# A change to a kernel

A Trainium2 kernel in raw Bass. Each change is traced through the code before it is run; then its result is given, and at the end why.

## The kernel

This version passes the check below. Parts that the changes do not touch are left out, as marked.

~~~python
from contextlib import ExitStack
import concourse.bass as bass
from concourse import mybir
F32 = mybir.dt.float32
F32R = mybir.dt.float32r
ALU = mybir.AluOpType
ACT = mybir.ActivationFunctionType
AX_X = mybir.AxisListType.X
P = 128
GROUPS = 32
EPS = (1e-5, 1e-6)
BANK = 512
VECTORS = ("gamma", "beta", "bv", "bq", "bk", "bp")
WIDE = VECTORS[3:]
def two_attention_layers(nc, x, layers, vectors, out):
    IMAGES, N, C = x.shape
    LAYERS = len(layers)
    UNITS = IMAGES * LAYERS
    KC = C // P
    NB = N // P
    HALVES = N // BANK
    CHUNKS = UNITS * HALVES
    QB = BANK // P
    SQ = 32
    BLOCKS = BANK // SQ
    QUARTERS = P // SQ
    BY_PE = 2
    BY_KEYS = 5
    W_COPIES = 2 * QUARTERS
    PER_GROUP = C // GROUPS
    WX = C + 2
    VX = 2 * C + 2
    SCALE = C ** -0.5
    NV = len(VECTORS)
    NR = NB // 2
# ... lines 36 to 41 stand in the diff
    vectors_of_layer = vectors.rearrange("(a l v) c -> a l v c", a=1, v=NV)
    out_rows = out.rearrange("b (k p) c -> b p k c", k=NB)
    def tile_of(c, kb):
        return (c * NB + kb) % TILES
    def exp_of(c, kb):
        return (c * NB + kb) % P_TILES
    ring_order = [("t", 0, h, k) for h in range(HALVES) for k in range(KC)]
    ring_order += [("S", 0, kb) for kb in range(NB)]
    ring_order += [("V", 0, m) for m in range(NB)]
    ring_order += [("S", 1, kb) for kb in range(NB)]
    ring_order += [("O", 0, j) for j in range(QB)]
    ring_order += [("t", 1, 0, k) for k in range(KC)]
    for u in range(1, UNITS):
        ring_order += [("V", u, m) for m in range(NB)]
        ring_order += [("S", 2 * u, kb) for kb in range(NB)]
        ring_order += [("O", 2 * u - 1, j) for j in range(2)]
        ring_order += [("t", u, 1, k) for k in range(KC)]
# ... lines 59 to 71 stand in the diff
        def ps(name):
            return ctx.enter_context(nc.psum_tensor(name, [P, BANK], F32))
        def sem(name):
            return ctx.enter_context(nc.semaphore(name))
        ident = sb("ident", [P, P])
        group_mean = sb("group_mean", [P, P])
        minus_half = sb("minus_half", [P, KC])
        xnat = sb("xnat", [P, IMAGES, NB, C])
        vec_cols = sb("vec_cols", [P, KC, LAYERS * NV])
        A_hi = sb("A_hi", [P, LAYERS, KC, C], F32R)
        A_lo = sb("A_lo", [P, LAYERS, KC, C], F32R)
        Wx_hi = sb("Wx_hi", [P, LAYERS, KC, WX], F32R)
        Wx_lo = sb("Wx_lo", [P, LAYERS, KC, WX], F32R)
        U0, D0, NATT = 0, KC, KC + 1
# ... lines 86 to 91 stand in the diff
        t_hi = sb("t_hi", [P, KC, N], F32R)
        t_lo = sb("t_lo", [P, KC, N], F32R)
        V = [sb(f"V{i}", [P, NB, VX], F32R) for i in range(2)]
        w_row = sb("w_row", [P, NB])
        R = sb("R", [P, BANK])
        neg_max = sb("neg_max", [P, QB])
        neg_less = sb("neg_less", [P, QB])
        neg_shift = sb("neg_shift", [P, QB])
        folded = sb("folded", [P, 2, BLOCKS])
        w_query = sb("w_query", [2 * SQ, HALVES, BLOCKS])
# ... lines 102 to 104 left out
        bn = sb("bn", [P, KC, NR, 6])
# ... lines 106 to 118 left out
        with ExitStack() as early:
            w_raw = {(l, k): sb(f"w_{k}{l}", [P, KC, C], stack=early)
                     for l in range(LAYERS) for k in ("wq", "wk", "wv", "wp")}
            vec_rows = sb("vec_rows", [LAYERS * NV, C], stack=early)
            wide = sb("wide", [P, LAYERS, len(WIDE), C], stack=early)
            wqT = sb("wqT", [P, LAYERS, KC, C], stack=early)
            wkT_bk = sb("wkT_bk", [P, LAYERS, KC, C + 1], stack=early)
            wvT = sb("wvT", [P, LAYERS, KC, C], stack=early)
            products = sb("products", [P, LAYERS, NATT, C], stack=early)
        P_hi = sb("P_hi", [P, P_TILES, BANK], F32R)
        P_lo = sb("P_lo", [P, P_TILES, BANK], F32R)
        ring = [ps(f"ring{i}") for i in range(RING)]
        X = ps("X")
        Z = ps("Z")
        def bank_of(*tile):
# ... lines 134 to 139 stand in the diff
        po_const = sem("po_const")
        po_bk = sem("po_bk")
        po_resid = sem("po_resid")
        po_r0 = sem("po_r0")
        po_P = sem("po_P")
# ... lines 145 to 151 left out
        pe_xT = sem("pe_xT")
# ... lines 153 to 163 left out
        ac_xT = sem("ac_xT")
        ac_xn = sem("ac_xn")
# ... lines 166 to 169 left out
        ac_P = sem("ac_P")
        dv_ones = sem("dv_ones")
        dv_const = sem("dv_const")
        dv_vec = sem("dv_vec")
        dv_A = sem("dv_A")
# ... lines 175 to 180 stand in the diff
        dv_xl = sem("dv_xl")
        dv_t = sem("dv_t")
        dv_V = sem("dv_V")
        dv_R = sem("dv_R")
        dv_max = sem("dv_max")
# ... lines 186 to 190 left out
        dv_O = sem("dv_O")
        AGGR, DEV, DEV2, VARC, VARE, R0SQ, RERR, RSTD, GAIN, GMUL, SHIFT = range(1, 12)
        STAT = SHIFT
        def count_R(c, kb):
            return c * (NB - 1) + kb
        def wait_for_x_low(engine, v, quarters):
            if v < IMAGES:
                engine.wait_ge(dv_xl, v * TQ + quarters)
            else:
                engine.wait_ge(po_xl, (v - IMAGES) * TQ + quarters)
        block = ctx.enter_context(nc.Block())
        @block.sync
        def _(sp):
            def load_image(b):
                for r in range(NR):
                    sp.dma_start(xnat[:, b, 2 * r:2 * r + 2, :], x_rows[b, :, 2 * r:2 * r + 2, :]
                                 ).then_inc(ld_x[b][r], 16)
            def load_weights(l, names):
                for name in names:
                    sp.dma_start(w_raw[l, name][:], layers[l][name].rearrange("(k p) d -> p k d", p=P)
                                 ).then_inc(ld_w[l, name], 16)
            def load_wide(l):
                at = VECTORS.index(WIDE[0])
                sp.dma_start(wide[:, l], vectors_of_layer[:, l, at:at + len(WIDE), :].to_broadcast([P, len(WIDE), C])
                             ).then_inc(ld_wide[l], 16)
            load_weights(0, ("wq", "wk"))
            load_image(0)
            load_weights(0, ("wv", "wp"))
            load_weights(1, ("wq", "wk"))
# ... lines 220 to 226 stand in the diff
                    sp.dma_start(out_rows[u % IMAGES, :, i, :], xnat[:, u % IMAGES, i, :]).then_inc(stored, 16)
            sp.wait_ge(stored, 16 * IMAGES * NB)
        @block.gpsimd
        def _(pool):
            nc.gpsimd.memset(ident[:], 1.0).then_inc(po_const, 1)
            nc.gpsimd.memset(group_mean[:], 1.0 / PER_GROUP).then_inc(po_const, 1)
            pool.wait_ge(po_const, 2)
            nc.gpsimd.affine_select(out=ident[:], in_=ident[:], compare_op=ALU.is_equal, fill=0.0, base=0,
# ... lines 235 to 239 left out
            pool.wait_ge(po_const, 4)
            nc.gpsimd.affine_select(out=gv, in_=gv, compare_op=ALU.is_ge, fill=0.0, base=PER_GROUP - 1,
                                    pattern=[[PER_GROUP, P // PER_GROUP], [0, PER_GROUP]],
                                    channel_multiplier=-1).then_inc(po_const, 1)
            def power(v):
# ... lines 245 to 251 stand in the diff
                pool.wait_ge(ac_P, c * NB + kb + 1)
                nc.gpsimd.tensor_tensor(P_lo[:, exp_of(c, kb), :], S[:, tile_of(c, kb), :],
                                        P_hi[:, exp_of(c, kb), :].bitcast(F32), ALU.subtract).then_inc(po_P, 1)
            def values_of_queries(u):
                pool.wait_ge(dv_V, (u + 1) * NB)
                if u > 1:
                    pool.wait_ge(dv_X, 4 * (u - 1))
                by_group = w_query[:, :, :].rearrange("p h (j g) -> p g h j", g=QUARTERS)
                pool.wait_ge(po_resid, (u + 1) * NB)
                for n in range(W_COPIES):
# ... lines 262 to 264 left out
                    nc.gpsimd.tensor_copy(by_group[to * SQ:(to + 1) * SQ, g],
                                          w_row[g * SQ:(g + 1) * SQ, :].rearrange("p (h j) -> p h j", j=QB)
                                          ).then_inc(po_w, 1)
                pool.wait_ge(po_w, u * W_COPIES)
            def x_low(v, q):
                h, k = divmod(q, KC)
                cols = slice(h * BANK, (h + 1) * BANK)
                pool.wait_ge(ac_xh, v * TQ + q + 1)
                nc.gpsimd.tensor_tensor(xn_lo[:, k, cols], xraw[:, k, cols], xn_hi[:, k, cols].bitcast(F32),
# ... lines 274 to 276 left out
            for l in range(LAYERS):
# ... lines 278 to 280 left out
            pool.wait_ge(dv_ob, 1)
            for u in range(UNITS):
# ... lines 283 to 290 left out
                if 0 < u < UNITS - 1:
                    power(u + 1)
                    for q in range(TQ):
                        x_low(u + 1, q)
                for kb in range(NB):
                    p_low(2 * u + 1, kb)
# ... lines 297 to 306 stand in the diff
                bank, dst = ((ring[4], wqT[:, l]), (ring[5], wkT_bk[:, l, :, 0:C]), (X, wvT[:, l]))[n]
                act.wait_ge(pe_wT, 3 * l + n + 1)
                nc.scalar.copy(dst, bank[:, :].rearrange("p (k c) -> p k c", k=KC)).then_inc(ac_wT, 1)
            def A_high(l, k):
                bank = ring[4 * l + k]
# ... lines 312 to 315 left out
            def Wx_high(l, k):
                bank = ring[2 + k][:, 0:C] if l == 0 else X[:, k * C:(k + 1) * C]
                act.wait_ge(pe_Wx, KC * l + (k + 1 if l == 0 else KC))
                nc.scalar.copy(Wx_hi[:, l, k, 0:C], bank).then_inc(ac_Wx, 1)
            def normalise(v, q):
                h, k = divmod(q, KC)
                act.wait_ge(dv_stat, v * STAT + SHIFT)
                cols = slice(h * BANK, (h + 1) * BANK)
                nc.scalar.activation(xraw[:, k, cols], xraw[:, k, cols], ACT.Identity, bias=shift[:, k:k + 1],
                                     scale=gain[:, k:k + 1]).then_inc(ac_xn, 1)
            def xn_high(v, q):
# ... lines 327 to 344 stand in the diff
            weight_transposed(0, 2)
            weight_transposed(1, 0)
            Wx_high(0, 0)
            Wx_high(0, 1)
            weight_transposed(1, 1)
            weight_transposed(1, 2)
            xn_high(0, 0)
            xn_high(0, 1)
            for k in range(KC):
                A_high(1, k)
            xn_high(0, 2)
            xn_high(0, 3)
            def t_high(u, h, k):
                act.wait_ge(pe_t, u * TQ + h * KC + k + 1)
                nc.scalar.activation(t_hi[:, k, h * BANK:(h + 1) * BANK], bank_of("t", u, h, k)[:], ACT.Identity,
                                     bias=att[:, u // IMAGES, U0 + k:U0 + k + 1]).then_inc(ac_t, 1)
            def v_high(u, m):
                if u >= 2:
                    act.wait_ge(pe_O, 2 * (u - 1) * QB)
# ... lines 364 to 370 left out
            def exponentials(c, kb):
                if c > 1:
                    act.wait_ge(pe_O, (c - 1) * QB)
# ... lines 374 to 377 left out
            for h in range(HALVES):
                for k in range(KC):
                    t_high(0, h, k)
            for k in range(KC):
# ... lines 382 to 389 stand in the diff
                score_copy(1, kb)
                if kb:
                    exponentials(0, kb - 1)
            exponentials(0, NB - 1)
            for q in range(TQ):
                normalise(1, q)
                if q:
                    xn_high(1, q - 1)
                if q == 2:
                    exponentials(1, 0)
            xn_high(1, TQ - 1)
            for kb in range(1, 6):
                if kb == 5:
                    t_high(1, 0, 0)
                exponentials(1, kb)
            t_high(1, 0, 1)
            for u in range(1, UNITS):
                before, first, second = 2 * u - 1, 2 * u, 2 * u + 1
                more = u < UNITS - 1
                for m in range(NB):
                    v_high(u, m)
                    if m in (2, 5):
# ... lines 412 to 439 stand in the diff
        @block.vector
        def _(dve):
            nc.vector.memset(R[:, 0:P], 1.0).then_inc(dv_ones, 1)
            nc.vector.memset(minus_half[:], -0.5)
            for v in V:
                nc.vector.memset(v[:, :, C:C + 2].bitcast(F32), 1.0)
            for l in range(LAYERS):
                nc.vector.memset(eps[:, l:l + 1], EPS[l])
                for wx in (Wx_hi, Wx_lo):
                    last = nc.vector.memset(wx[:, l, :, C + 1:WX].bitcast(F32), 0.0)
# ... lines 450 to 456 stand in the diff
            def A_low(l, k):
                bank = ring[4 * l + k]
                dve.wait_ge(ac_A, KC * l + k + 1)
                nc.vector.scalar_tensor_tensor(A_lo[:, l, k, :], bank[:, 0:C], SCALE,
# ... lines 461 to 464 left out
            def Wx_low(l, k):
                bank = ring[2 + k][:, 0:C] if l == 0 else X[:, k * C:(k + 1) * C]
# ... lines 467 to 475 left out
            def output_bias(l):
                dve.wait_ge(ld_wide[l], 16)
                dve.wait_ge(pe_ob, LAYERS)
                nc.vector.tensor_tensor(out_bias[:, l, :], Z[:, l * C:(l + 1) * C], wide[:, l, WIDE.index("bp"), :],
                                        ALU.add).then_inc(dv_ob, 1)
            def channel_statistics(v):
                dve.wait_ge(dv_bn, v * NR + NR)
                for k in range(KC):
                    last = nc.vector.bn_aggr(mv[:, k, :], bn[:, k, :, :].rearrange("p b s -> p (b s)"))
                last.then_inc(dv_stat, 1)
            def group_deviation(v):
                at = v * STAT
                dve.wait_ge(pe_gm, v + 1)
                nc.vector.tensor_copy(gmean[:], Z[:, C:C + KC])
                dve.wait_ge(dv_stat, at + AGGR)
                nc.vector.tensor_tensor(dev[:], mv[:, :, 0], Z[:, C:C + KC], ALU.subtract).then_inc(dv_stat, 1)
                dve.wait_ge(dv_stat, at + DEV)
                nc.vector.tensor_tensor(dev2[:], dev[:], dev[:], ALU.mult).then_inc(dv_stat, 1)
                dve.wait_ge(dv_stat, at + DEV2)
                nc.vector.tensor_tensor(var_c[:], dev2[:], mv[:, :, 1], ALU.add).then_inc(dv_stat, 1)
            def variance(v):
                dve.wait_ge(pe_gv, v + 1)
                nc.vector.tensor_scalar(var_e[:], Z[:, C:C + KC], eps[:, v // IMAGES:v // IMAGES + 1], None, ALU.add
                                        ).then_inc(dv_stat, 1)
            def affine_map(v):
                at = v * STAT
                gamma, beta = (vec_cols[:, :, (v // IMAGES) * NV + n] for n in range(2))
                dve.wait_ge(po_r0, v + 1)
                nc.vector.tensor_tensor(r0sq[:], r0[:], r0[:], ALU.mult).then_inc(dv_stat, 1)
                dve.wait_ge(dv_stat, at + R0SQ)
                nc.vector.scalar_tensor_tensor(r_err[:], r0sq[:], -0.5, var_e[:], ALU.mult, ALU.mult
                                               ).then_inc(dv_stat, 1)
                dve.wait_ge(dv_stat, at + RERR)
                nc.vector.scalar_tensor_tensor(rstd[:], r_err[:], 1.5, r0[:], ALU.add, ALU.mult).then_inc(dv_stat, 1)
                dve.wait_ge(dv_stat, at + RSTD)
                nc.vector.tensor_tensor(gain[:], rstd[:], gamma, ALU.mult).then_inc(dv_stat, 1)
                dve.wait_ge(dv_stat, at + GAIN)
                nc.vector.tensor_tensor(gain_mean[:], gain[:], gmean[:], ALU.mult).then_inc(dv_stat, 1)
                dve.wait_ge(dv_stat, at + GMUL)
                nc.vector.tensor_tensor(shift[:], beta, gain_mean[:], ALU.subtract).then_inc(dv_stat, 1)
            def normalise(v, quarters=range(TQ)):
                dve.wait_ge(dv_stat, v * STAT + SHIFT)
                for q in quarters:
                    h, k = divmod(q, KC)
                    cols = slice(h * BANK, (h + 1) * BANK)
                    nc.vector.tensor_scalar(xraw[:, k, cols], xraw[:, k, cols], gain[:, k:k + 1], shift[:, k:k + 1],
                                            ALU.mult, ALU.add).then_inc(dv_xn, 1)
            def xn_low(v, q):
                h, k = divmod(q, KC)
                cols = slice(h * BANK, (h + 1) * BANK)
                dve.wait_ge(ac_xh, v * TQ + q + 1)
                nc.vector.tensor_tensor(xn_lo[:, k, cols], xraw[:, k, cols], xn_hi[:, k, cols].bitcast(F32),
                                        ALU.subtract).then_inc(dv_xl, 1)
            dve.wait_ge(pe_vec, 1)
            nc.vector.tensor_copy(vec_cols[:], X[:, 0:KC * LAYERS * NV].rearrange("p (k r) -> p k r", k=KC)
                                  ).then_inc(dv_vec, 1)
            for r in range(NR):
# ... lines 533 to 536 left out
            variance(0)
            A_low(0, 1)
            affine_map(0)
            normalise(0, range(0, 2))
# ... lines 541 to 544 left out
            normalise(0, range(2, 4))
# ... lines 546 to 549 left out
            def t_low(u, h, k):
                dve.wait_ge(ac_t, u * TQ + h * KC + k + 1)
                cols = slice(h * BANK, (h + 1) * BANK)
                nc.vector.scalar_tensor_tensor(t_lo[:, k, cols], bank_of("t", u, h, k)[:],
                                               att[:, u // IMAGES, U0 + k:U0 + k + 1],
                                               t_hi[:, k, cols].bitcast(F32), ALU.add, ALU.subtract).then_inc(dv_t, 1)
            def v_low(u, m):
# ... lines 557 to 560 left out
                nc.vector.tensor_scalar(w_row[:, m:m + 1], bank[:, C:C + 1], att[:, u // IMAGES, D0:D0 + 1], None,
                                        ALU.add).then_inc(dv_V, 1)
            def running_max(c, kb):
                dve.wait_ge(ac_S, c * NB + kb + 1)
                if kb > 1:
                    dve.wait_ge(dv_R, count_R(c, kb - 1))
                earlier = R[:] if kb > 1 else S[:, tile_of(c, 0), :]
                nc.vector.tensor_tensor(R[:], bank_of("S", c, kb)[:], earlier, ALU.max).then_inc(dv_R, 1)
            def query_maxima(c):
                dve.wait_ge(pe_R, c + 1)
                nc.vector.tensor_reduce(neg_max[:], X[:, :].rearrange("p (j n) -> p j n", j=QB), AX_X, ALU.max,
                                        negate=True).then_inc(dv_max, 1)
            def query_shift(c):
                dve.wait_ge(dv_V, c // 2 * NB + (c % 2 + 1) * QB)
                w = w_row[:, (c % 2) * QB:(c % 2 + 1) * QB]
                dve.wait_ge(dv_max, c + 1)
# ... lines 577 to 583 stand in the diff
                dve.wait_ge(dv_fold, 7 * n + 1)
# ... lines 585 to 590 stand in the diff
                nc.vector.tensor_tensor(folded[0:half, 1, :], at[0][0:half], folded[0:half, 0, :], ALU.min
                                        ).then_inc(dv_fold, 1)
                dve.wait_ge(dv_fold, 7 * n + 4)
                nc.vector.tensor_copy(at[1][0:quarter], folded[quarter:half, 1, :])
                nc.vector.tensor_copy(at[1][quarter:half], folded[0:quarter, 1, :]).then_inc(dv_fold, 1)
                dve.wait_ge(dv_fold, 7 * n + 5)
                nc.vector.tensor_tensor(at[2][0:half], at[1][0:half], folded[0:half, 1, :], ALU.min
                                        ).then_inc(dv_fold, 1)
                w = w_query[:, c % 2, :]
                dve.wait_ge(po_w, c // 2 * W_COPIES)
                dve.wait_ge(dv_fold, 7 * n + 6)
                nc.vector.tensor_tensor(at[3][0:half], at[2][0:half], w, ALU.subtract).then_inc(dv_fold, 1)
                dve.wait_ge(dv_fold, 7 * n + 7)
                nc.vector.tensor_tensor(spread[0:half, :], at[3][0:half], w, ALU.add)
                nc.vector.tensor_tensor(spread[half:P, :], at[3][0:half], w, ALU.add).then_inc(dv_X, 1)
                dve.wait_ge(dv_X, 2 * n + 1)
                nc.vector.transpose(X[:], spread[:, :, None].to_broadcast([P, BLOCKS, SQ])).then_inc(dv_X, 1)
# ... lines 608 to 614 left out
            def output(c, j):
                n, bank = c * QB + j, bank_of("O", c, j)
                inv = row_inv[:, n % 2:n % 2 + 1]
                dve.wait_ge(pe_O, n + 1)
                nc.vector.reciprocal(inv, bank[:, C:C + 1]).then_inc(dv_inv, 1)
                dve.wait_ge(po_resid, n + 1)
                dve.wait_ge(dv_inv, n + 1)
                rows = xnat[:, (c // 2) % IMAGES, (c % 2) * QB + j, :]
                nc.vector.scalar_tensor_tensor(rows, bank[:, 0:C], inv, rows, ALU.mult, ALU.add).then_inc(dv_O, 1)
            for k in range(KC):
                t_low(0, 0, k)
# ... lines 626 to 628 left out
            for k in range(KC):
                t_low(0, 1, k)
            for l in range(LAYERS):
# ... lines 632 to 636 left out
            for kb in range(1, NB):
                running_max(0, kb)
                if kb <= NR:
                    statistics_of(1, kb - 1)
                if kb == NR:
                    channel_statistics(1)
            group_deviation(1)
            for m in range(QB):
# ... lines 645 to 648 left out
            variance(1)
            for m in range(QB, NB):
                v_low(0, m)
            shifted(0, 0)
            affine_map(1)
            shifted(0, 1)
            for kb in range(1, NB):
                running_max(1, kb)
# ... lines 657 to 666 left out
            for q in range(2, TQ):
# ... lines 668 to 670 left out
            for j in range(QB):
                output(0, j)
                if j in (1, 3):
                    t_low(1, 0, j // 2)
            for u in range(1, UNITS):
                before, first, second = 2 * u - 1, 2 * u, 2 * u + 1
                more = u < UNITS - 1
                for m in range(NB):
                    v_low(u, m)
                    if u > 1 and m in (1, 4):
# ... lines 681 to 687 stand in the diff
                for kb in range(4):
                    shifted(first, kb)
                output(before, 1)
                shifted(first, 4)
                t_low(u, 1, 0)
                shifted(first, 5)
                t_low(u, 1, 1)
# ... lines 695 to 724 stand in the diff
                if not more:
                    shifted(second, 2)
                    shifted(second, 3)
# ... lines 728 to 740 stand in the diff
                    output(first, 2)
                    output(first, 3)
            for j in range(QB):
                output(CHUNKS - 1, j)
        @block.tensor
        def _(pe):
            def transpose_weight(l, n):
                name, bank = (("wq", ring[4]), ("wk", ring[5]), ("wv", X))[n]
# ... lines 749 to 751 left out
                elif name == "wv":
                    pe.wait_ge(dv_vec, 1)
                for kd in range(KC):
                    for kc in range(KC):
                        last = nc.tensor.transpose(bank[:, kd * C + kc * P:kd * C + (kc + 1) * P],
                                                   w_raw[l, name][:, kc, kd * P:(kd + 1) * P], ident[:])
                last.then_inc(pe_wT, 1)
            def A_product(l, mc):
                bank = ring[4 * l + mc]
# ... lines 761 to 766 left out
            def Wx_product(l, mc):
                pe.wait_ge(ac_wT, 3 * l + 3)
                pe.wait_ge(ld_w[l, "wp"], 16)
                bank = ring[2 + mc][:, 0:C] if l == 0 else X[:, mc * C:(mc + 1) * C]
# ... lines 771 to 773 left out
                last.then_inc(pe_Wx, 1)
            def output_bias(l):
                pe.wait_ge(ld_w[l, "wp"], 16)
                r = l * NV + VECTORS.index("bv")
                for kd in range(KC):
# ... lines 779 to 792 stand in the diff
                pe.wait_ge(dv_stat, v * STAT + VARC)
                nc.tensor.matmul(Z[:, C:C + KC], group_mean[:], var_c[:], start=True, stop=True).then_inc(pe_gv, 1)
            def keep_running(n):
                for _ in range(n):
                    nc.tensor.matmul(Z[:, 0:P], R[:, 0:P], R[:, 0:P], start=True, stop=True)
# ... lines 798 to 802 left out
            for k in range(KC):
                last = nc.tensor.transpose(X[:, k * LAYERS * NV:(k + 1) * LAYERS * NV],
                                           vec_rows[:, k * P:(k + 1) * P], ident[0:LAYERS * NV, 0:LAYERS * NV])
            last.then_inc(pe_vec, 1)
            transpose_weight(0, 1)
            for r in range(NR):
# ... lines 809 to 815 stand in the diff
            output_bias(0)
            transpose_weight(1, 0)
            mean_of_groups(0)
            Wx_product(0, 0)
            variance_of_groups(0)
# ... lines 821 to 823 left out
            pe.wait_ge(dv_stat, VARE)
# ... lines 825 to 828 left out
            def wait_for_bank(*tile):
                n = ring_place[tile] - RING
                if n < 0:
                    if tile[0] == "S":
                        pe.wait_ge(dv_A, LAYERS * KC)
                    return
                kind, *at = ring_order[n]
                if kind == "t":
                    pe.wait_ge(dv_t, at[0] * TQ + at[1] * KC + at[2] + 1)
                elif kind == "V":
                    pe.wait_ge(dv_V, at[0] * NB + at[1] + 1)
                elif kind == "O":
                    pe.wait_ge(dv_O, at[0] * QB + at[1] + 1)
                elif at[1] == 0:
# ... lines 843 to 845 left out
            def t_product(u, h, k):
                l = u // IMAGES
# ... lines 848 to 856 left out
                cols = slice(h * BANK, (h + 1) * BANK)
                mine = slice(k * P, (k + 1) * P)
# ... lines 859 to 864 left out
            def values(u, m):
                l = u // IMAGES
                wait_for_bank("V", u, m)
                wait_for_x_low(pe, u, (m // QB + 1) * KC)
                bank = bank_of("V", u, m)[:, 0:WX]
                rows = slice(m * P, (m + 1) * P)
# ... lines 871 to 876 left out
            def scores(c, kb):
                u, h = divmod(c, 2)
                pe.wait_ge(dv_t, u * TQ + (h + 1) * KC)
                wait_for_bank("S", c, kb)
                bank = bank_of("S", c, kb)
                keys = slice(kb * P, (kb + 1) * P)
                cols = slice(h * BANK, (h + 1) * BANK)
                for kc in range(KC):
                    nc.tensor.matmul(bank[:], xn_lo[:, kc, keys], t_hi[:, kc, cols], start=(kc == 0), stop=False)
                    nc.tensor.matmul(bank[:], xn_hi[:, kc, keys], t_lo[:, kc, cols], start=False, stop=False)
# ... lines 887 to 903 stand in the diff
                    pe.wait_ge(dv_D, c * NB)
                else:
                    pe.wait_ge(dv_Wx, LAYERS * KC)
                for j in range(QB):
                    last = nc.tensor.transpose(X[:, j * P:(j + 1) * P], R[:, j * P:(j + 1) * P], ident[:])
                last.then_inc(pe_R, 1)
            def shift_to_all(c):
                pe.wait_ge(dv_shift, 2 * c + 2)
                for j in range(QB):
                    last = nc.tensor.transpose(X[:, j * P:(j + 1) * P], neg_shift[:, j:j + 1].to_broadcast([P, P]),
                                               ident[:])
                last.then_inc(pe_M, 1)
            def attend(c, j, kb):
                v, tile, mine = V[(c // 2) % 2], exp_of(c, kb), slice(j * P, (j + 1) * P)
                bank = bank_of("O", c, j)
                nc.tensor.matmul(bank[:, 0:C + 2], P_hi[:, tile, mine], v[:, kb, 0:C + 2], start=(kb == 0), stop=False)
                nc.tensor.matmul(bank[:, 0:C], P_hi[:, tile, mine], v[:, kb, C + 2:VX], start=False, stop=False)
                last = nc.tensor.matmul(bank[:, 0:C + 2], P_lo[:, tile, mine], v[:, kb, 0:C + 2],
# ... lines 922 to 937 stand in the diff
                    if kb == 0:
                        wait_for_bank("O", c, j)
                    attend(c, j, kb)
            for h in range(HALVES):
                for k in range(KC):
                    t_product(0, h, k)
# ... lines 944 to 953 stand in the diff
                    maxima_by_query(0)
                    variance_of_groups(1)
                if m == 5:
                    shift_to_all(0)
# ... lines 958 to 966 left out
                t_product(1, 0, k)
            for u in range(1, UNITS):
                before, first, second = 2 * u - 1, 2 * u, 2 * u + 1
                more = u < UNITS - 1
# ... lines 971 to 979 stand in the diff
                            t_product(u + 1, 0, k)
                for m in range(NB):
# ... lines 982 to 999 stand in the diff
            for j in range(QB):
                for kb in range(BY_KEYS, NB):
                    attend(CHUNKS - 1, j, kb)
_L0 = {"gamma": "L0_conv_gamma", "beta": "L0_conv_beta", "wq": "L0_conv_wq", "bq": "L0_conv_bq", "wk": "L0_conv_wk",
# ... lines 1004 to 1007 left out
def kernel(**inputs):
# ... lines 1009 to 1014 left out
    def dram(name, a):
        a = _np.ascontiguousarray(a)
        arrays[f"in_{name}"] = a
        return nc.dram_tensor(f"in_{name}", a.shape, _mybir.dt.from_np(a.dtype), kind="ExternalInput").ap()
# ... lines 1019 to 1021 left out
    out = nc.dram_tensor("out_0", inputs["x"].shape, _mybir.dt.float32, kind="ExternalOutput").ap()
# ... lines 1023 to 1026 left out
~~~

## The check

Each version is built for the chip and then run in the instruction-level simulator with its race detector on. The run must end, and the outputs must be finite and agree with the reference within bounds. A version can fail by a data race, a semaphore race, a deadlock, NaN or inf, wrong values, a read of memory that it has not written, or a refusal by the build. The simulator fills memory that was never written with NaN and refuses most reads of bytes that still belong to an earlier tile.

## Change 1, to the kernel above

~~~diff
--- before.py
+++ after.py
@@ -36,6 +36,7 @@
     TQ = KC * HALVES
     RING = 6
     TILES = 12
+    MOVED = 16 * QUARTERS * KC
     P_TILES = 16
     assert C == 256 and N == 1024 and IMAGES == 2 and LAYERS == 2
     x_rows = x.rearrange("b (k p) c -> b p k c", k=NB)
@@ -59,13 +60,13 @@
         ring_order += [("O", 2 * u - 1, j) for j in range(2, QB)]
         ring_order += [("S", 2 * u + 1, kb) for kb in range(NB)]
         if u < UNITS - 1:
-            ring_order += [("O", 2 * u, j) for j in range(2)]
+            ring_order += [("O", 2 * u, j) for j in range(QB)]
             ring_order += [("t", u + 1, 0, k) for k in range(KC)]
-            ring_order += [("O", 2 * u, j) for j in range(2, QB)]
         else:
             ring_order += [("O", 2 * u, j) for j in range(QB)]
     ring_order += [("O", CHUNKS - 1, j) for j in range(QB)]
     ring_place = {tile: n for n, tile in enumerate(ring_order)}
+    between = nc.dram_tensor("between", [IMAGES, N, C], F32, kind="Internal").ap()
     with ExitStack() as ctx:
         def sb(name, shape, dt=F32, stack=ctx):
             return stack.enter_context(nc.sbuf_tensor(name, shape, dt))
@@ -86,6 +87,7 @@
         att = sb("att", [P, LAYERS, NATT])
         eps = sb("eps", [P, LAYERS])
         out_bias = sb("out_bias", [P, LAYERS, C])
+        moved = sb("moved", [P, KC, NB, QUARTERS, SQ])
         xraw = sb("xraw", [P, KC, N])
         xn_hi = sb("xn_hi", [P, KC, N], F32R)
         xn_lo = sb("xn_lo", [P, KC, N], F32R)
@@ -134,6 +136,8 @@
             return ring[ring_place[tile] % RING]
         ld_x = [[sem(f"ld_x{b}_{r}") for r in range(NR)] for b in range(IMAGES)]
         ld_w = {(l, k): sem(f"ld_{k}{l}") for l in range(LAYERS) for k in ("wq", "wk", "wv", "wp")}
+        st_x = [[sem(f"st_x{b}_{r}") for r in range(NR)] for b in range(IMAGES)]
+        mv_x = {(v, r): sem(f"mv_x{v}_{r}") for v in range(1, UNITS) for r in range(NR)}
         ld_vec = sem("ld_vec")
         ld_wide = [sem(f"ld_wide{l}") for l in range(LAYERS)]
         stored = sem("stored")
@@ -175,6 +179,7 @@
         dv_Wx = sem("dv_Wx")
         dv_ob = sem("dv_ob")
         dv_att = sem("dv_att")
+        dv_turn = sem("dv_turn")
         dv_bn = sem("dv_bn")
         dv_stat = sem("dv_stat")
         dv_xn = sem("dv_xn")
@@ -220,7 +225,26 @@
             load_wide(0)
             load_weights(1, ("wv", "wp"))
             load_wide(1)
+            def load_moved(v, r, n=1):
+                source = x[v] if v < IMAGES else between[v - IMAGES]
+                pieces = source.rearrange("(t j) (k a c) -> k a j t c", j=SQ, k=KC, c=SQ)
+                place = moved[:, :, :, :, :].rearrange("p k i g c -> p k (i g) c")
+                tokens = slice(2 * QUARTERS * r, 2 * QUARTERS * (r + n))
+                for k in range(KC):
+                    for a in range(QUARTERS):
+                        sp.dma_start(place[a * SQ:(a + 1) * SQ, k, tokens, :], pieces[k, a, :, tokens, :]
+                                     ).then_inc(mv_x[v, r], 16)
+            load_moved(1, 0, NR)
             load_image(1)
+            for b in range(IMAGES):
+                for r, n in ((0, 2), (2, 1), (3, 1)):
+                    for i in range(2 * r, 2 * (r + n)):
+                        sp.wait_ge(dv_O, b * NB + i + 1)
+                        sp.dma_start(between[b, i * P:(i + 1) * P, :], xnat[:, b, i, :]).then_inc(st_x[b][i // 2], 16)
+                    sp.wait_ge(dv_turn, b * NR + r + n)
+                    for s in range(r, r + n):
+                        sp.wait_ge(st_x[b][s], 32)
+                    load_moved(IMAGES + b, r, n)
             for u in range(UNITS - IMAGES, UNITS):
                 for i in range(NB):
                     sp.wait_ge(dv_O, u * NB + i + 1)
@@ -245,7 +269,12 @@
                 pool.wait_ge(dv_stat, v * STAT + VARE)
                 nc.gpsimd.tensor_tensor(r0[:], var_e[:], minus_half[:], ALU.pow).then_inc(po_r0, 1)
             def residual(u, i):
-                pool.wait_ge(pe_xT, u * NR + i // 2 + 1)
+                if u == 0:
+                    pool.wait_ge(pe_xT, i // 2 + 1)
+                elif u < IMAGES:
+                    pool.wait_ge(ld_x[u][i // 2], 16)
+                else:
+                    pool.wait_ge(st_x[u - IMAGES][i // 2], 32)
                 rows = xnat[:, u % IMAGES, i, :]
                 nc.gpsimd.tensor_tensor(rows, rows, out_bias[:, u // IMAGES, :], ALU.add).then_inc(po_resid, 1)
             def p_low(c, kb):
@@ -297,10 +326,8 @@
         @block.scalar
         def _(act):
             act.dma_start(vec_rows[:], vectors).then_inc(ld_vec, 16)
-            def raw_rows(v, r, bank):
-                act.wait_ge(pe_xT, v * NR + r + 1)
-                if v:
-                    wait_for_x_low(act, v - 1, TQ)
+            def raw_rows(r, bank):
+                act.wait_ge(pe_xT, r + 1)
                 nc.scalar.copy(xraw[:, :, 2 * r * P:2 * (r + 1) * P], bank[:, :].rearrange("p (k n) -> p k n", k=KC)
                                ).then_inc(ac_xT, 1)
             def weight_transposed(l, n):
@@ -327,18 +354,16 @@
                 h, k = divmod(q, KC)
                 if v:
                     act.wait_ge(pe_S, v * 2 * NB)
-                if v == 1:
-                    act.wait_ge(ac_xn, q + 1)
-                elif v and q >= KC:
-                    act.wait_ge(ac_xn, TQ + (v - 2) * KC + q - KC + 1)
+                if v:
+                    act.wait_ge(ac_xn, (v - 1) * TQ + q + 1)
                 else:
-                    act.wait_ge(dv_xn, (TQ + (v - 2) * KC if v else 0) + q + 1)
+                    act.wait_ge(dv_xn, q + 1)
                 cols = slice(h * BANK, (h + 1) * BANK)
                 nc.scalar.copy(xn_hi[:, k, cols], xraw[:, k, cols]).then_inc(ac_xh, 1)
             weight_transposed(0, 0)
             weight_transposed(0, 1)
             for r in range(NR):
-                raw_rows(0, r, ring[2 + r % 2])
+                raw_rows(r, ring[2 + r % 2])
                 if r == 1:
                     A_high(0, 0)
             A_high(0, 1)
@@ -382,8 +407,6 @@
                 Wx_high(1, k)
             for kb in range(NB):
                 score_copy(0, kb)
-                if kb < NR:
-                    raw_rows(1, kb, Z)
             for m in range(NB):
                 v_high(0, m)
             for kb in range(NB):
@@ -412,28 +435,21 @@
                         exponentials(before, 6 + m // 3)
                 for kb in range(NB):
                     score_copy(first, kb)
-                    if more and kb in (3, 6):
-                        raw_rows(u + 1, kb // 3 - 1, Z)
                 for kb in range(NB):
                     if kb in (3, 4):
                         t_high(u, 1, kb - 3)
-                    if more and kb == 6:
-                        raw_rows(u + 1, 2, Z)
                     exponentials(first, kb)
                 for kb in range(NB):
                     score_copy(second, kb)
-                    if kb == 0 and more:
-                        raw_rows(u + 1, 3, Z)
                 if more:
-                    for q in range(KC):
-                        xn_high(u + 1, q)
-                    for q in range(KC, TQ):
+                    for q in range(TQ):
                         normalise(u + 1, q)
-                    for q in range(KC, TQ):
-                        xn_high(u + 1, q)
+                        if q:
+                            xn_high(u + 1, q - 1)
+                    xn_high(u + 1, TQ - 1)
                 for kb in range(6):
-                    if more and kb in (2, 3):
-                        t_high(u + 1, 0, kb - 2)
+                    if more and kb in (4, 5):
+                        t_high(u + 1, 0, kb - 4)
                     exponentials(second, kb)
             for kb in range(6, NB):
                 exponentials(CHUNKS - 1, kb)
@@ -450,7 +466,16 @@
             last.then_inc(dv_const, 1)
             dve.wait_ge(dv_const, 1)
             def statistics_of(v, r):
-                dve.wait_ge(ac_xT, v * NR + r + 1)
+                if v == 0:
+                    dve.wait_ge(ac_xT, r + 1)
+                else:
+                    if v > 1:
+                        wait_for_x_low(dve, v - 1, TQ)
+                    dve.wait_ge(mv_x[v, 0 if v == 1 or r == 1 else r], MOVED)
+                    nc.vector.transpose(xraw[:, :, 2 * r * P:2 * (r + 1) * P],
+                                        moved[:, :, 2 * r:2 * r + 2].rearrange("p k i g c -> p k (i g c)")
+                                        ).then_inc(dv_turn, 1)
+                    dve.wait_ge(dv_turn, (v - 1) * NR + r + 1)
                 for k in range(KC):
                     last = nc.vector.bn_stats(bn[:, k, r, :], xraw[:, k, 2 * r * P:2 * (r + 1) * P])
                 last.then_inc(dv_bn, 1)
@@ -577,7 +602,7 @@
                 nc.vector.tensor_tensor(neg_less[:], neg_max[:], w, ALU.subtract).then_inc(dv_shift, 1)
                 dve.wait_ge(dv_shift, 2 * c + 1)
                 nc.vector.tensor_tensor(neg_shift[:], neg_less[:], w, ALU.add).then_inc(dv_shift, 1)
-            def maxima_to_all(c):
+            def maxima_to_all(c, meanwhile=lambda: None):
                 half, quarter, n = 2 * SQ, SQ, c - BY_PE
                 dve.wait_ge(dv_R, count_R(c, NB - 1))
                 nc.vector.transpose(X[:], R[:]).then_inc(dv_fold, 1)
@@ -585,6 +610,7 @@
                 nc.vector.tensor_reduce(folded[:, 0, :], X[:, :].rearrange("p (b n) -> p b n", n=SQ), AX_X, ALU.max,
                                         negate=True).then_inc(dv_fold, 1)
                 dve.wait_ge(dv_fold, 7 * n + 2)
+                meanwhile()
                 at = [X[:, BLOCKS * m:BLOCKS * (m + 1)] for m in range(4)]
                 nc.vector.tensor_copy(at[0][0:half], folded[half:P, 0, :]).then_inc(dv_fold, 1)
                 dve.wait_ge(dv_fold, 7 * n + 3)
@@ -681,7 +707,7 @@
                         shifted(before, 6 + m // 3)
                 for kb in range(1, NB):
                     running_max(first, kb)
-                    if more and kb in (3, 6):
+                    if more and kb in (4, 7):
                         statistics_of(u + 1, kb // 3 - 1)
                 maxima_to_all(first)
                 output(before, 0)
@@ -695,30 +721,23 @@
                 shifted(first, 6)
                 shifted(first, 7)
                 output(before, 2)
+                output(before, 3)
+                def statistics_again():
+                    if more:
+                        variance(u + 1)
+                        affine_map(u + 1)
+                for kb in range(1, 5):
+                    running_max(second, kb)
                 if more:
                     statistics_of(u + 1, 2)
-                output(before, 3)
+                running_max(second, 5)
+                running_max(second, 6)
+                running_max(second, 7)
                 if more:
                     statistics_of(u + 1, 3)
                     channel_statistics(u + 1)
-                running_max(second, 1)
-                running_max(second, 2)
-                if more:
                     group_deviation(u + 1)
-                running_max(second, 3)
-                if more:
-                    variance(u + 1)
-                running_max(second, 4)
-                if more:
-                    affine_map(u + 1)
-                running_max(second, 5)
-                if more:
-                    normalise(u + 1, range(1))
-                running_max(second, 6)
-                if more:
-                    normalise(u + 1, range(1, 2))
-                running_max(second, 7)
-                maxima_to_all(second)
+                maxima_to_all(second, statistics_again)
                 output(first, 0)
                 shifted(second, 0)
                 shifted(second, 1)
@@ -728,13 +747,13 @@
                 output(first, 1)
                 if more:
                     shifted(second, 2)
-                    t_low(u + 1, 0, 0)
                     shifted(second, 3)
-                    t_low(u + 1, 0, 1)
                     output(first, 2)
                     shifted(second, 4)
                     shifted(second, 5)
                     output(first, 3)
+                    t_low(u + 1, 0, 0)
+                    t_low(u + 1, 0, 1)
                 else:
                     for kb in range(4, NB):
                         shifted(second, kb)
@@ -779,14 +798,17 @@
                     last = nc.tensor.matmul(Z[:, l * C:(l + 1) * C], vec_cols[:, kd, r:r + 1].to_broadcast([P, P]),
                                             w_raw[l, "wp"][:, kd, :], start=(kd == 0), stop=(kd == KC - 1))
                 last.then_inc(pe_ob, 1)
-            def transpose_rows(bank, v, r):
+            def transpose_rows(bank, r):
                 for k in range(KC):
                     for i in range(2):
                         last = nc.tensor.transpose(bank[:, (2 * k + i) * P:(2 * k + i + 1) * P],
-                                                   xnat[:, v % IMAGES, 2 * r + i, k * P:(k + 1) * P], ident[:])
+                                                   xnat[:, 0, 2 * r + i, k * P:(k + 1) * P], ident[:])
                 last.then_inc(pe_xT, 1)
             def mean_of_groups(v):
-                pe.wait_ge(ac_xT, v * NR + NR)
+                if v == 0:
+                    pe.wait_ge(ac_xT, NR)
+                elif v == 1:
+                    pe.wait_ge(dv_ob, LAYERS)
                 pe.wait_ge(dv_stat, v * STAT + AGGR)
                 nc.tensor.matmul(Z[:, C:C + KC], group_mean[:], mv[:, :, 0], start=True, stop=True).then_inc(pe_gm, 1)
             def variance_of_groups(v):
@@ -809,7 +831,7 @@
                 pe.wait_ge(ld_x[0][r], 16)
                 if r >= 2:
                     pe.wait_ge(ac_xT, r - 1)
-                transpose_rows(ring[2 + r % 2], 0, r)
+                transpose_rows(ring[2 + r % 2], r)
                 if r < KC:
                     A_product(0, r)
             transpose_weight(0, 2)
@@ -887,17 +909,6 @@
                     last = nc.tensor.matmul(bank[:], xn_hi[:, kc, keys], t_hi[:, kc, cols],
                                             start=False, stop=(kc == KC - 1))
                 last.then_inc(pe_S, 1)
-            def next_rows(v, r):
-                if r == 0:
-                    pe.wait_ge(dv_stat, (v - 1) * STAT + VARE)
-                    pe.wait_ge(dv_ob, LAYERS)
-                else:
-                    pe.wait_ge(ac_xT, v * NR + r)
-                if v < IMAGES:
-                    pe.wait_ge(ld_x[v][r], 16)
-                else:
-                    pe.wait_ge(dv_O, (v - IMAGES) * NB + 2 * r + 2)
-                transpose_rows(Z, v, r)
             def maxima_by_query(c):
                 pe.wait_ge(dv_R, count_R(c, NB - 1))
                 if c:
@@ -922,16 +933,18 @@
                                         start=False, stop=(kb == NB - 1))
                 if kb == NB - 1:
                     last.then_inc(pe_O, 1)
-            def attention(c, before_third, before_last):
+            def attention(c, behind, statistics=False):
                 pe.wait_ge(po_P, (c + 1) * NB)
                 for j in range(QB):
                     wait_for_bank("O", c, j)
                     for kb in range(NB):
                         attend(c, j, kb)
-                    if j == 1:
-                        before_third()
-                    if j == 2:
-                        before_last()
+                        if statistics and (j, kb) == (1, 2):
+                            mean_of_groups(c // 2 + 1)
+                        if statistics and (j, kb) == (1, 6):
+                            variance_of_groups(c // 2 + 1)
+                    if j in behind:
+                        behind[j]()
             def attention_by_keys(c, kb):
                 pe.wait_ge(po_P, c * NB + kb + 1)
                 for j in range(QB):
@@ -944,10 +957,6 @@
             Wx_product(1, 1)
             for kb in range(NB):
                 scores(0, kb)
-                if kb < NR:
-                    next_rows(1, kb)
-                if kb == 6:
-                    mean_of_groups(1)
             for m in range(NB):
                 values(0, m)
                 if m == 2:
@@ -971,9 +980,6 @@
                 def second_half():
                     for k in range(KC):
                         t_product(u, 1, k)
-                def third_rows():
-                    if more:
-                        next_rows(u + 1, 2)
                 def next_first_half():
                     if more:
                         for k in range(KC):
@@ -982,18 +988,10 @@
                     values(u, m)
                 for kb in range(NB):
                     scores(first, kb)
-                    if more and kb in (2, 5):
-                        next_rows(u + 1, kb // 3)
-                attention(before, second_half, third_rows)
+                attention(before, {1: second_half})
                 for kb in range(NB):
                     scores(second, kb)
-                    if kb == 0 and more:
-                        next_rows(u + 1, 3)
-                    if more and kb == 2:
-                        mean_of_groups(u + 1)
-                    if more and kb == 4:
-                        variance_of_groups(u + 1)
-                attention(first, next_first_half, lambda: None)
+                attention(first, {3: next_first_half}, more)
             for kb in range(BY_KEYS):
                 attention_by_keys(CHUNKS - 1, kb)
             pe.wait_ge(po_P, CHUNKS * NB)
~~~

### Trace

**Step 1. Hunks in order.**
Sizes: KC=2, NB=8, NR=4, TQ=4, QUARTERS=4, UNITS=4, STAT=11.
- Constant `MOVED` = 16·4·2 = 128.
- Ring order: `O(2u, 0..3)` now precedes `t(u+1, 0, k)`. New DRAM tensor `between`.
- New SBUF `moved` [128,2,8,4,32], 8192 B per partition.
- New semaphores `st_x` (8), `mv_x` (12), `dv_turn`.
- SP: `load_moved`, stores of units 0 and 1 to `between`, reloads of them.
- Pool: `residual` waits on `pe_xT`, `ld_x` or `st_x`.
- ACT: `raw_rows` only for image 0; `xn_high` waits change; calls move.
- DVE: `statistics_of` transposes `moved` into `xraw`; `maxima_to_all` gets `meanwhile`; calls reordered.
- PE: `next_rows` deleted; `mean_of_groups` waits altered; `attention` takes `behind` and `statistics`; calls removed from the scores loops.

**Step 2. Space.**
The large tensors, in bytes per partition:
- ident + group_mean 1024
- xnat 16384
- A 8192
- Wx 8256
- xraw/xn_hi/xn_lo 24576
- t 16384
- V 32896
- R 2048
- S 24576 (if 12 tiles; its declaration is left out)
- P_hi/P_lo 65536
- out_bias 2048
- moved 8192

The sum is 210112. Small tensors add about 1.3 KB, giving about 211400 against about 208 KiB (224 KiB less the 16 KiB scratch, by the Trainium skill's SBUF page). The early tensors need 42000 B, which the 65536 B of P_hi/P_lo exceeds. It fits on these figures, with S's size inferred.

**Step 3. Does `load_moved` place the right data?**
`pieces[k, a]` is [j=32, t, c=32], and its target is partitions a·32+j, block t, column c. Each (k, a) DMA adds 16, and eight of them give 128 = `MOVED`. Unit 1 uses `mv_x[1,0]` for all r. Units 2 and 3 use keys 0, 2, 3, and the reader picks `0 if v == 1 or r == 1 else r`. The DVE block transpose moves (a·32+j, t·32+c) to (a·32+c, t·32+j), which is channel by token, as `xraw` expects. Both operands are [128,2,256] fp32 in SBUF. Values and counts agree.

**Step 4. Are `moved` and `between` ordered?**
Reload (2+b, r, n) waits `dv_turn` ≥ b·4+r+n.
- b=0, r=0, n=2: 2, the first two turns of unit 1.
- b=1, r=3, n=1: 8, the last turn of unit 2.

The DRAM read waits `st_x[b][s]` ≥ 32, the full count of its two stores. Full counts mean landed data, so reuse is closed by those two waits.

**Step 5. `xnat` in `residual`.**
The transposes that read image 1 are gone, so `ld_x[1][i // 2]` ≥ 16 suffices for u=1. For u=2, `st_x[0][i // 2]` ≥ 32 comes after the store's read, which SP issued behind `dv_O` ≥ i+1. The overwrite is ordered.

**Step 6. `xraw` reuse with `raw_rows(1, …)` removed.**
The removed wait was `wait_for_x_low(act, v - 1, TQ)`. For v>1 the DVE takes it: `dv_xl` ≥ 8 for v=2, `po_xl` ≥ 4 for v=3. For v=1 there is no explicit wait. `xn_low(0, q)` on the DVE waited `ac_xh` ≥ q+1, which covers the ACT reads. Its own reads come before `t_low`, whose `ac_t` wait follows PE products of the low part; part of `t_product` is left out. No fault is shown here.

**Step 7. `xn_high` counts.**
ACT now normalises all four quarters of each unit v≥1, so `(v - 1) * TQ + q + 1` gives 1..4, 5..8, 9..12. `dv_xn` is used only for v=0, with 1..4. These match.

**Step 8. Ring order against PE order.**
`O(first, 0)` follows `S(second, 2)` by six places, and `t(u+1,0,0)` follows `S(second, 6)`. `V(u+1, 4)` waits for `t(u+1,0,0)`. PE runs `attention(first, {3: next_first_half}, more)`, so t follows O3, as in the ring. The DVE runs `t_low(u + 1, 0, ·)` after `output(first, 3)`. No cycle.

**Step 9. Group statistics for units 2 and 3.**
`attention(first, …)` calls `mean_of_groups(c // 2 + 1)` with c=2 and c=4, hence v=2 and v=3, at (j, kb)=(1,2). `variance_of_groups` follows at (1,6). The DVE reaches `group_deviation(u + 1)` after `running_max(second, 7)`, and PE's banks there need only `S(second, 2)` and `S(second, 3)`. `meanwhile` then waits `pe_gv` and `po_r0`. These rounds can progress.

**Step 10. Group statistics for unit 1. Who calls `mean_of_groups(1)`?**
The old loop over `scores(0, kb)` held `if kb == 6: mean_of_groups(1)`. The hunk `-944,10 +957,6` removes four lines: the two of `next_rows` and these two. The loop is now only `scores(0, kb)`. The remaining printed calls are `mean_of_groups(0)` in the prologue and `mean_of_groups(c // 2 + 1)`, which starts at v=2. The new branch `elif v == 1: pe.wait_ge(dv_ob, LAYERS)` is never entered by a printed call.

Could an unprinted line hold one? Unprinted lines are unchanged. An extra call there would have raised `pe_gm` one too far in the passing version, where calls 0, 1, 2, 3 were all printed and `group_deviation(v)` waits exactly v+1.

**Step 11. Following the missing increment.**
`pe_gm` is 1 after the prologue. On the DVE, `running_max(0, kb)` runs with `statistics_of(1, 0..3)`, then `channel_statistics(1)` brings `dv_stat` to 11+AGGR = 12. Then `group_deviation(1)` executes `dve.wait_ge(pe_gm, v + 1)`, needing 2.

PE finishes `scores(0, ·)` and values 0 to 2. It then runs `maxima_by_query(0)`, which needs `dv_R` ≥ 7, already reached, and `variance_of_groups(1)`, which waits `dv_stat` ≥ 11+VARC = 15. Increments 13 to 15 (`DEV`, `DEV2`, `VARC`) come only from `group_deviation(1)`. The next `pe_gm` increment is in `attention(2, …)`, far behind that wait in PE's in-order stream. DVE waits for PE and PE waits for DVE.

**Step 12. Anything met earlier?**
Up to here the new traffic is the image-1 load of `moved` and four transposes, closed in steps 3, 4 and 6. Semaphores grow by 21, and the printed names leave the total under the 256 on the core, of which some are reserved. Whether the unprinted PE lines call `attention` with its old arguments is not shown.

**Step 13. Weighing.**
The stall is certain on every schedule: `pe_gm` stops at 1 while DVE needs 2, and PE needs `dv_stat` 15 while it stands at 12. Nothing earlier is shown to fail. The forecast is a deadlock during unit 0, at `group_deviation(1)` and `variance_of_groups(1)`.

Verdict before the run: it deadlocks (chance of passing: 3 in 100).

### Result

The version deadlocked.

~~~text
DeadlockException: Deadlock detected!
simulate(): machine quiescent with 45 timeline(s) still parked — deadlock:
  core 0 I-1290: parked on SemWait { wait: SyncWait { sync_type: semaphore, id: 153, ant_name: Some("pe_gm"), wait_mode: sem_ge_imm, wait_value: Some(2), wait_reg: None }, receive_overhead_ns: 7 }
  core 0 I-2343: parked on SemWait { wait: SyncWait { sync_type: semaphore, id: 180, ant_name: Some("dv_stat"), wait_mode: sem_ge_imm, wait_value: Some(15), wait_reg: None }, receive_overhead_ns: 29 }
[cut]
~~~

## Trying a fix

Steps 10 and 11 found this: I-1290 is `group_deviation(1)` needing `pe_gm` 2, and I-2343 is `variance_of_groups(1)` needing `dv_stat` 15. The repair restores only `mean_of_groups(1)` at `kb == 6`, ahead of PE's variance wait; the removed `next_rows` calls stay removed.

~~~diff
--- before.py
+++ after.py
@@ -958,4 +958,6 @@
             for kb in range(NB):
                 scores(0, kb)
+                if kb == 6:
+                    mean_of_groups(1)
             for m in range(NB):
                 values(0, m)
~~~

The restored call waits for `dv_ob` 2 and `dv_stat` 12. The DVE reaches 12 after `running_max(0, 4)`, whose scores PE has already issued, so no new cycle forms. It raises `pe_gm` to 2 and frees `DEV` through `VARC`. No space or semaphore is added. The remaining risk is a fault in the rounds of units 2 and 3, which the stall hid; their printed counts for `dv_turn`, `st_x` and `mv_x` agree. Chance of passing: 88 in 100.

The patched version passed the check.

The run confirms that the restored call ends the stall and that the reordered rounds of units 2 and 3 pass in the simulator; the patched version was not run on a chip. The patch cures the fault and gives up no part of the change. `scores(0, 7)` again stands behind the wait for unit 1's statistics. Between this loop and the `values(0, m)` loop would also do by the printed waits, untested.

## Why change 1 failed

The deciding rule comes from the code: the increment that a wait needs must not lie behind that wait in its own engine's stream, nor behind one that depends on it. Before the change the mean stood in the tensor stream ahead of the variance of the same unit, so the exchange with the Vector engine could advance. A chip would hang too (not run): the Trainium skill's page "Debugging Trainium Hangs" names unsatisfiable semaphore waits as a cause.

The trace in hindsight. The forecast was right. Step 10 decided it, by listing every printed `mean_of_groups` call, and step 11 followed the counts. Step 2 rested on the unprinted size of `S` and a guess for the small tensors, and step 6 on partly unprinted `t_product`. The result settles that the build accepts the space. Step 12 left open whether unprinted lines call `attention` with old arguments; the program that was built, and the patched version, which adds only the restored call and passes, settle that they do not. The patched version also bears out steps 3 to 9 in the simulator, though not for a chip.

To carry over. When a block is removed because its data movement is obsolete, list every call in it and check that each semaphore it raised still reaches every waited count, including the first unit, which a moved loop may no longer cover.
